# A change to a kernel

A Trainium2 kernel in Tile for eight cores. Each change is traced through the code before it is run; then its result is given, and at the end why.

## The inputs

From the reference program:

~~~python
kernel_name = 'mk_adaln_d1_jaxref_r8_93625d'
~~~

The reference program's inputs, by name, type and shape, before any split over the cores:

~~~text
L0_attn_x: bfloat16 [4, 512, 512]
L0_attn_wq_a: bfloat16 [128, 512]
L0_attn_q_a_ln_w: bfloat16 [128]
L0_attn_wq_b: bfloat16 [4096, 128]
L0_attn_wkv_a: bfloat16 [96, 512]
L0_attn_kv_a_ln_w: bfloat16 [32]
L0_attn_wkv_b: bfloat16 [6144, 32]
L0_attn_wo: bfloat16 [512, 4096]
L0_ffn_w_gate: bfloat16 [1376, 512]
L0_ffn_w_up: bfloat16 [1376, 512]
L0_ffn_w_down: bfloat16 [512, 1376]
L0_c: bfloat16 [4, 512]
L0_wmod: bfloat16 [512, 3072]
~~~

## The kernel

This version passes the check below.

~~~python
import contextlib
import math
import ml_dtypes
import numpy as np
import concourse.bass as bass
import concourse.tile as tile
from concourse import mybir
BF = mybir.dt.bfloat16
F32 = mybir.dt.float32
F16 = mybir.dt.float16
ALU = mybir.AluOpType
AF = mybir.ActivationFunctionType
AX = mybir.AxisListType
P = 128
NCORES = 8
GROUPS = [list(range(8))]
BATCH = ("core_a", "core_b")
ALL = ("core_a", "core_b", "hbm")
SCALE = 128 ** -0.5 * (0.1 * math.log(128.0) + 1.0) ** 2
NEG = -1e30
NI = 1376
IC = 172
def input_shard_spec():
    return {
        "L0_attn_x": (BATCH, None, None),
        "L0_c": (BATCH, None),
        "L0_attn_wq_b": (ALL, None),
        "L0_attn_wkv_b": (ALL, None),
        "L0_attn_wo": (None, ALL),
        "L0_ffn_w_gate": (ALL, None),
        "L0_ffn_w_up": (ALL, None),
        "L0_ffn_w_down": (ALL, None),
    }
def _slots(p):
    return [3 - p, p, 1 - p, 2 - 2 * p]
def _tables():
    dim, base, factor = 64, 10000.0, 128.0
    def corr(r):
        return dim * math.log(1024 / (r * 2 * math.pi)) / (2 * math.log(base))
    low = max(math.floor(corr(32.0)), 0)
    high = min(math.ceil(corr(1.0)), dim - 1)
    hi = high + 0.001 if low == high else float(high)
    ramp = np.clip((np.arange(dim // 2, dtype=np.float32) - low) / (hi - low), 0.0, 1.0)
    keep = 1.0 - ramp
    extra = 1.0 / base ** (np.arange(0, dim, 2, dtype=np.float32) / dim)
    inv = extra / factor * (1.0 - keep) + extra * keep
    f = np.outer(np.arange(512, dtype=np.float32), inv)
    cos, sin = np.cos(f).astype(np.float32), np.sin(f).astype(np.float32)
    tk = np.zeros((2, P, 4, 2, 32), np.float32)
    tq = np.zeros((2, P, 2, 2, 256), np.float32)
    for p in range(2):
        for s, t in enumerate(_slots(p)):
            tk[p, :, s, 0] = cos[t * P:(t + 1) * P]
            tk[p, :, s, 1] = sin[t * P:(t + 1) * P]
            if s < 2:
                c = np.repeat(cos[t * P:(t + 1) * P].T, 4, axis=0)
                d = np.repeat(sin[t * P:(t + 1) * P].T, 4, axis=0)
                for j in range(2):
                    tq[p, :, 0, j, s * P:(s + 1) * P] = c
                    tq[p, :, 1, j, s * P:(s + 1) * P] = d
    cst = np.zeros((P, 448), np.float32)
    cst[:, 0:128] = np.eye(P)
    q, k = np.arange(P)[:, None], np.arange(P)[None, :]
    cst[:, 128:256] = np.where(k <= q, 0.0, NEG)
    cst[:, 320:448] = np.where(k <= q, 0.0, NEG).T
    for i in range(32):
        cst[64 + 2 * i, 256 + i] = 1.0
        cst[64 + 2 * i + 1, 256 + 32 + i] = 1.0
    bf = ml_dtypes.bfloat16
    return (tk.reshape(2 * P, 256), tq.astype(np.float16).reshape(2 * P, 1024), cst.astype(bf),
            np.eye(P, dtype=np.float16))
def kernel(tc: tile.TileContext, ins: dict, outs: list) -> None:
    nc = tc.nc
    out = outs[0]
    x, c, wmod = ins["L0_attn_x"], ins["L0_c"], ins["L0_wmod"]
    wqa, wkva = ins["L0_attn_wq_a"], ins["L0_attn_wkv_a"]
    wqb, wkvb, wo = ins["L0_attn_wq_b"], ins["L0_attn_wkv_b"], ins["L0_attn_wo"]
    wg, wu, wd = ins["L0_ffn_w_gate"], ins["L0_ffn_w_up"], ins["L0_ffn_w_down"]
    tk_np, tq_np, cst_np, idh_np = _tables()
    tk_d = nc.inline_tensor(tk_np, name="tabk")
    tq_d = nc.inline_tensor(tq_np, name="tabq")
    cst_d = nc.inline_tensor(cst_np, name="tabc")
    idh_d = nc.inline_tensor(idh_np, name="tabi")
    par = nc.partition_id() % 2
    with contextlib.ExitStack() as ctx:
        wp = ctx.enter_context(tc.sbuf_pool(name="w", bufs=1))
        work = ctx.enter_context(tc.sbuf_pool(name="work", bufs=3))
        pmm = ctx.enter_context(tc.psum_pool(name="pmm", bufs=3))
        pst = ctx.enter_context(tc.psum_pool(name="pst", bufs=3))
        pac = ctx.enter_context(tc.psum_pool(name="pac", bufs=2))
        def mm(shape, dt=F32):
            return pmm.tile(shape, dt, tag="mm", name="mm")
        def st(shape, dt=F32):
            return pst.tile(shape, dt, tag="st", name="st")
        def ac(shape, dt=F32):
            return pac.tile(shape, dt, tag="acc", name="acc")
        def W(shape, dt, name):
            return wp.tile(shape, dt, name=name)
        xs = W([P, 4, 512], BF, "xs")
        cst = W([P, 448], BF, "cst")
        idh = W([P, P], F16, "idh")
        wqkv = W([P, 2, 512], BF, "wqkv")
        cT = W([P, 4], BF, "cT")
        wmt = {}
        wmp = ctx.enter_context(tc.sbuf_pool(name="wmp", bufs=4))
        one = ctx.enter_context(tc.sbuf_pool(name="one", bufs=1))
        def load_wm(i, eng):
            wmt[i] = wmp.tile([P, 4, 512], BF, tag="wm", name="wm")
            eng.dma_start(out=wmt[i][:], in_=wmv[:, :, 512 * i:512 * i + 512])
        wmv = wmod[:, :].rearrange("(k p) n -> p k n", p=P)
        wq_sb = W([P, 4, 128], BF, "wq_sb")
        wk_sb = W([64, 4, 32], BF, "wk_sb")
        wv_sb = W([P, 4, 32], BF, "wv_sb")
        kvb = wkvb[:, :].rearrange("(h d) r -> d h r", d=192)
        tk = W([P, 4, 64], F32, "tk")
        tq = W([P, 2, 512], F16, "tq")
        qlwB = W([P, P], BF, "qlwB")
        kvw = W([P, 32], BF, "kvw")
        wo_sb = W([P, 4, 512], BF, "wo_sb")
        wgu = W([86, 2, 2, 512], BF, "wgu")
        wd_sb = W([64, NI], BF, "wd_sb")
        offs = [(3 - par), par, (1 - par), (2 - par * 2)]
        load_wm(1, nc.sync)
        nc.scalar.dma_start(out=cT[:], in_=c[0, :].rearrange("(k p) -> p k", p=P))
        nc.scalar.dma_start(out=cst[:], in_=cst_d[:, :])
        for s in range(4):
            nc.sync.dma_start(out=xs[:, s, :], in_=x[0, bass.ds(offs[s] * P, P), :])
        load_wm(0, nc.sync)
        nc.scalar.dma_start(out=wqkv[:, 0, :], in_=wqa[:, :])
        nc.scalar.dma_start(out=wqkv[0:96, 1, :], in_=wkva[:, :])
        nc.scalar.dma_start(out=wq_sb[:], in_=wqb[:, :].rearrange("(h d) q -> d h q", d=P))
        nc.scalar.dma_start(out=wk_sb[:], in_=kvb[0:64])
        nc.gpsimd.dma_start(out=idh[:], in_=idh_d[:, :])
        nc.gpsimd.dma_start(out=qlwB[:], in_=ins["L0_attn_q_a_ln_w"][:].rearrange("(o r) -> o r", o=1).broadcast_to([P, P]))
        nc.gpsimd.dma_start(out=kvw[:], in_=ins["L0_attn_kv_a_ln_w"][:].rearrange("(o r) -> o r", o=1).broadcast_to([P, 32]))
        nc.sync.dma_start(out=tq[:].rearrange("p a b -> p (a b)"), in_=tq_d[bass.ds(par * P, P), :])
        nc.sync.dma_start(out=tk[:].rearrange("p a b -> p (a b)"), in_=tk_d[bass.ds(par * P, P), :])
        warm = W([P, 1], F32, "warm")
        nc.vector.memset(warm[:], 0.0)
        nc.scalar.activation(warm[:], warm[:], AF.Exp)
        ident = cst[:, 0:128]
        maskn = cst[:, 128:256]
        maskT = cst[:, 320:448]
        ones32 = W([P, P], F32, "ones32")
        nc.gpsimd.memset(ones32[:], 1.0)
        eps5 = W([P, 1], F32, "eps5")
        nc.vector.memset(eps5[:], 1e-5)
        ones16 = W([P, P], F16, "ones16")
        nc.gpsimd.memset(ones16[:], 1.0)
        nmx = [W([P, P], F16, f"nmx{i}") for i in range(2)]
        for t in nmx:
            nc.gpsimd.memset(t[:], 0.0)
        early = tc.manual_schedule(engines={mybir.EngineType.Pool})
        early.__enter__()
        e = W([P, 4], F32, "silu_e")
        nc.scalar.activation(e[:], cT[:], AF.Exp, scale=-1.0)
        nc.vector.tensor_scalar(e[:], e[:], 1.0, None, ALU.add)
        nc.vector.reciprocal(e[:], e[:])
        nc.vector.tensor_tensor(e[:], cT[:], e[:], ALU.mult)
        scH = W([P, 2, 4], BF, "scH")
        nc.vector.tensor_copy(scH[:, 0], e[:])
        nc.vector.tensor_tensor(scH[:, 1], e[:], scH[:, 0], ALU.subtract)
        def modcol(i):
            ps = mm([P, 4])
            for m in range(4):
                for k in range(8):
                    nc.tensor.matmul(ps[:, m:m + 1], wmt[i][:, k % 4, P * m:P * (m + 1)], scH[:, k // 4, k % 4:k % 4 + 1],
                                     start=(k == 0), stop=(k == 7))
            return ps
        wT = W([P, 4, 224], BF, "wT")
        ps = mm([P, 4, 96], BF)
        for k in range(4):
            nc.tensor.transpose(ps[:, k, :], wqkv[0:96, 1, P * k:P * (k + 1)], ident[0:96, 0:96])
        nc.scalar.copy(wT[:, :, 0:96], ps[:])
        ps = mm([P, 4, 128], BF)
        for k in range(4):
            nc.tensor.transpose(ps[:, k, :], wqkv[:, 0, P * k:P * (k + 1)], ident)
        nc.scalar.copy(wT[:, :, 96:224], ps[:])
        mv = W([P, 4, 2], F32, "mv")
        xT = W([P, 4, 512], BF, "xT")
        for s in range(4):
            bs = work.tile([P, 6], F32, tag="bs", name="bs")
            nc.vector.bn_stats(bs[:], xs[:, s, :])
            nc.vector.bn_aggr(mv[:, s, :], bs[:])
            ps = mm([P, 4, P], BF)
            for k in range(4):
                nc.tensor.transpose(ps[:, k, :], xs[:, s, P * k:P * (k + 1)], ident)
            nc.scalar.copy(xT[:, :, P * s:P * (s + 1)], ps[:])
        wcat = W([P, 3, 32, 4], F16, "wcat")
        ps = mm([P, 4, 32])
        ps2 = mm([P, 2, 4, 32])
        for h in range(4):
            nc.tensor.matmul(ps[:, h, :], wq_sb[0:64, h, :], wk_sb[:, h, :], start=True, stop=True)
        for h in range(4):
            nc.tensor.matmul(ps2[:, :, h, :], wq_sb[64:128, h, :], cst[64:128, 256:320], start=True, stop=True)
        nc.scalar.copy(wcat[:, 0].rearrange("p r h -> p h r"), ps[:])
        nc.vector.tensor_copy(wcat[:, 1:3].rearrange("p j r h -> p j h r"), ps2[:])
        wq_all = W([P, 8, 384], F16, "wq_all")
        with tc.collective(replica_groups=GROUPS, shared_outs=[wq_all[:]], sems=1) as cc:
            inc = cc.remote_dma_broadcast_einops(wq_all[:], wcat[:].rearrange("p j r h -> p (j r h)"), remote_sem=cc.sems[0], repeat="R p f -> S p R f")
            cc.wait_inc(cc.sems[0], inc, acquire=[wq_all[:]])
        nc.gpsimd.dma_start(out=wgu[:, 0], in_=wg[:, :].rearrange("(a p) n -> p a n", p=86))
        nc.gpsimd.dma_start(out=wgu[:, 1], in_=wu[:, :].rearrange("(a p) n -> p a n", p=86))
        nc.gpsimd.dma_start(out=wd_sb[:], in_=wd[:, :])
        nc.gpsimd.dma_start(out=wv_sb[:], in_=kvb[64:192])
        nc.gpsimd.dma_start(out=wo_sb[:], in_=wo[:, :].rearrange("(b p) n -> p b n", p=P))
        for i in (2, 5, 3, 4):
            load_wm(i, nc.gpsimd)
        ca = W([P, 4], F32, "ca")
        sca = W([P, 4, 2], F16, "sca")
        ps = modcol(1)
        nc.vector.tensor_scalar(ca[:], ps[:], 1.0, None, ALU.add)
        wS = W([P, 4, 224], F16, "wS")
        for k in range(4):
            nc.vector.tensor_scalar(wS[:, k, :], wT[:, k, :], ca[:, k:k + 1], None, ALU.mult)
        nc.vector.tensor_scalar(sca[:, :, 0], ca[:], -1.0, None, ALU.mult)
        v5 = W([P, 4], F32, "v5")
        nc.vector.tensor_scalar(v5[:], mv[:, :, 1], 1e-5, None, ALU.add)
        ep = W([P, 4], F32, "ep")
        nc.vector.tensor_scalar(ep[:], v5[:], 1e-6, None, ALU.mult)
        stt = W([P, 4, 2], F16, "stt")
        nc.vector.tensor_copy(stt[:, :, 0], mv[:, :, 0])
        r1 = W([P, 4], F32, "r1")
        sd = W([P, 4], F32, "sd")
        nc.scalar.activation(sd[:], mv[:, :, 1], AF.Sqrt, bias=eps5[:])
        nc.vector.reciprocal(r1[:], sd[:])
        nc.vector.tensor_copy(stt[:, :, 1], sd[:])
        nc.vector.tensor_tensor(tk[:], tk[:], r1[:].unsqueeze(2).to_broadcast([P, 4, 64]), ALU.mult)
        augT = W([2, 4, P], F16, "augT")
        ps = mm([2, 4, P], F16)
        for s in range(4):
            nc.tensor.transpose(ps[:, s, :], stt[:, s, :], idh[:])
        nc.vector.tensor_copy(augT[:], ps[:])
        psq = st([P, 2, P])
        psk = st([P, 4, 96])
        parts = [(psq[:, s, :], s, 96, 224) for s in range(2)] + [(psk[:, s, :], s, 0, 96) for s in range(4)]
        for dst, s, lo, hi in parts:
            for k in range(4):
                nc.tensor.matmul(dst, xT[:, k, P * s:P * (s + 1)], wS[:, k, lo:hi], start=(k == 0 and s == 0), stop=False, skip_group_check=True)
        ps = modcol(0)
        nc.vector.tensor_copy(sca[:, :, 1], ps[:])
        augW = W([2, 224], F16, "augW")
        ps = mm([2, 224])
        for k in range(4):
            nc.tensor.matmul(ps[:], sca[:, k, :], wT[:, k, :], start=(k == 0), stop=(k == 3))
        nc.vector.tensor_copy(augW[:], ps[:])
        for dst, s, lo, hi in parts:
            nc.tensor.matmul(dst, augT[:, s, :], augW[:, lo:hi], start=False, stop=True, skip_group_check=True)
        rr = W([P, 6], F32, "rr")
        junk = W([P, 3, P], F32, "junk")
        ss = W([P, 6], F32, "ss")
        jk4 = junk[:, 2].rearrange("p (s r) -> p s r", r=32)
        for s in range(2):
            nc.scalar.activation(junk[:, s], psq[:, s, :], AF.Square, accum_out=ss[:, s:s + 1])
        nc.scalar.activation(jk4, psk[:, :, 0:32], AF.Square)
        nc.vector.tensor_reduce(ss[:, 2:6], jk4, AX.X, ALU.add)
        nc.vector.scalar_tensor_tensor(rr[:, 0:2], ss[:, 0:2], 1.0 / 128, ep[:, 0:2], ALU.mult, ALU.add)
        nc.vector.scalar_tensor_tensor(rr[:, 2:6], ss[:, 2:6], 1.0 / 32, ep[:], ALU.mult, ALU.add)
        rs6 = W([P, 6], F32, "rs6")
        nc.scalar.activation(rs6[:], rr[:], AF.Sqrt)
        nc.vector.reciprocal(rr[:], rs6[:])
        nc.scalar.activation(warm[:], rs6[:, 0:1], AF.Exp, scale=-1.0)
        qn = W([P, 2, P], F16, "qn")
        qlT = W([P, 256], F16, "qlT")
        ps = mm([P, 2, P], F16)
        for s in range(2):
            nc.vector.scalar_tensor_tensor(qn[:, s, :], psq[:, s, :], rr[:, s:s + 1], qlwB[:], ALU.mult, ALU.mult)
            nc.tensor.transpose(ps[:, s, :], qn[:, s, :], idh[:])
        nc.vector.tensor_copy(qlT[:], ps[:].rearrange("p a b -> p (a b)"))
        Q = wp.tile([P, 32, 256], F16, tag="Qo", name="Q")
        def qproj(g):
            p1 = mm([P, 2, 256])
            for j in range(2):
                nc.tensor.matmul(p1[:, j, :], wq_all[:, g, P * (j + 1):P * (j + 2)], qlT[:], start=True, stop=True)
            ab = work.tile([P, 3, 256], F16, tag="ab", name="ab")
            nc.scalar.copy(ab[:, 0:2], p1[:])
            p2 = mm([P, 256])
            nc.tensor.matmul(p2[:], wq_all[:, g, 0:P], qlT[:], start=True, stop=True)
            nc.scalar.copy(ab[:, 2], p2[:])
            nc.sync.dma_start(out=Q[0:32, 4 * g:4 * g + 4, :], in_=ab[:, 2, :])
            u = work.tile([P, 2, 256], F16, tag="u", name="u")
            v = work.tile([P, 2, 256], F16, tag="v", name="v")
            nc.vector.tensor_tensor(u[:].rearrange("p a b -> p (a b)"), ab[:, 0:2].rearrange("p a b -> p (a b)"), tq[:, 0, :], ALU.mult)
            nc.vector.tensor_tensor(v[:].rearrange("p a b -> p (a b)"), ab[:, 0:2].rearrange("p a b -> p (a b)"), tq[:, 1, :], ALU.mult)
            rp = work.tile([P, 2, 256], F16, tag="rp", name="rp")
            nc.vector.tensor_tensor(rp[:, 0], u[:, 0], v[:, 1], ALU.subtract)
            nc.sync.dma_start(out=Q[32:64, 4 * g:4 * g + 4, :], in_=rp[:, 0, :])
            nc.vector.tensor_tensor(rp[:, 1], u[:, 1], v[:, 0], ALU.add)
            nc.sync.dma_start(out=Q[64:96, 4 * g:4 * g + 4, :], in_=rp[:, 1, :])
        qproj(0)
        kvaug = W([P, 4, 33], F16, "kvaug")
        kcat = W([P, 4, 97], F16, "kcat")
        nc.gpsimd.memset(kvaug[:, :, 32:33], 1.0)
        nc.gpsimd.memset(kcat[:, :, 96:97], 1.0)
        tkv = tk[:].rearrange("p s (a f) -> p s a f", a=2)
        kpe = psk[:, :, 32:96].rearrange("p s (f t) -> p s f t", t=2)
        ra = W([P, 4, 4, 32], F32, "ra")
        nc.vector.tensor_tensor(ra[:, 0], kpe[:, :, :, 0], tkv[:, :, 0, :], ALU.mult)
        nc.vector.tensor_tensor(ra[:, 1], kpe[:, :, :, 1], tkv[:, :, 1, :], ALU.mult)
        nc.vector.tensor_tensor(ra[:, 2], kpe[:, :, :, 1], tkv[:, :, 0, :], ALU.mult)
        nc.vector.tensor_tensor(ra[:, 3], kpe[:, :, :, 0], tkv[:, :, 1, :], ALU.mult)
        nc.vector.tensor_tensor(kcat[:, :, 32:64], ra[:, 0], ra[:, 1], ALU.subtract)
        nc.vector.tensor_tensor(kcat[:, :, 64:96], ra[:, 2], ra[:, 3], ALU.add)
        for s in range(4):
            nc.vector.scalar_tensor_tensor(kvaug[:, s, 0:32], psk[:, s, 0:32], rr[:, 2 + s:3 + s], kvw[:], ALU.mult, ALU.mult)
        nc.vector.tensor_copy(kcat[:, :, 0:32], kvaug[:, :, 0:32])
        KT = W([97, 4, P], F16, "KT")
        ps = mm([97, 4, P], F16)
        for s in range(4):
            nc.tensor.transpose(ps[:, s, :], kcat[:, s, :], idh[:])
        nc.scalar.copy(KT[:], ps[:])
        early.__exit__(None, None, None)
        O = W([P, 2, 32, 32], F16, "O")
        OT = W([P, 8, 256], F16, "OT")
        held = {}
        def s_items(g):
            nm = nmx[g % 2]
            nv = nm[:, 0:8].rearrange("p (h t) -> p h t", t=2)
            def one_head(h):
                ps = mm([P, 384])
                H = 4 * g + h
                nc.tensor.matmul(ps[:], Q[0:96, H, 0:P], KT[0:96, 0:3, :].rearrange("p a b -> p (a b)"), start=True, stop=False, skip_group_check=True)
                nc.tensor.matmul(ps[:, 0:P], ident, maskn, start=False, stop=True, skip_group_check=True)
                nc.vector.tensor_reduce(nv[:, h, 0:1], ps[:], AX.X, ALU.max, negate=True)
            def second():
                ps = mm([P, 4, P])
                for h in range(4):
                    nc.tensor.matmul(ps[:, h, :], Q[0:96, 4 * g + h, P:256], KT[0:96, 1, :], start=(h == 0), stop=False, skip_group_check=True)
                nc.tensor.matmul(ps[:], ident, maskn.unsqueeze(1).to_broadcast([P, 4, P]), start=False, stop=True, skip_group_check=True)
                nc.vector.tensor_reduce(nv[:, :, 1], ps[:], AX.X, ALU.max, negate=True)
            def last():
                ps = mm([P, 4, P])
                for h in range(4):
                    nc.tensor.matmul(ps[:, h, :], Q[0:96, 4 * g + h, bass.ds(par * P, P)], KT[0:96, 3, :], start=True, stop=True, skip_group_check=True)
                mw = work.tile([P, 4, 1], F16, tag="mw", name="mw")
                nc.vector.tensor_reduce(mw[:, :, 0], ps[:], AX.X, ALU.max, negate=True)
                nc.vector.tensor_tensor(nv[:, :, bass.ds(par, 1)], nv[:, :, bass.ds(par, 1)], mw[:], ALU.min)
            return [lambda h=h: one_head(h) for h in range(4)] + [second, last]
        def nm_row(g):
            pt = ac([P, P], F16)
            nc.tensor.transpose(pt[:], nmx[g % 2][:], idh[:])
            nT = work.tile([8, P], F16, tag="nT", name="nT")
            nc.scalar.copy(nT[:], pt[0:8, :])
            nc.sync.dma_start(out=Q[96:97, 4 * g:4 * g + 4, :], in_=nT[:])
        def e_items(g):
            G = slice(4 * g, 4 * g + 4)
            e0 = work.tile([P, 4, P], F16, tag="e0", name="e0")
            e1 = work.tile([P, 4, 2, P], F16, tag="e1", name="e1")
            e2 = work.tile([P, 4, P], F16, tag="e2", name="e2")
            e3 = work.tile([P, 4, P], F16, tag="e3", name="e3")
            held[g] = (e0, e1, e2, e3)
            def diag():
                p = st([P, 512])
                nc.tensor.matmul(p[:], KT[:, 0, :], Q[0:97, G, 0:P], start=True, stop=False)
                nc.tensor.matmul(p[:], ident, maskT.unsqueeze(1).to_broadcast([P, 4, P]), start=False, stop=True)
                nc.scalar.activation(e0[:].rearrange("p a b -> p (a b)"), p[:], AF.Exp, scale=SCALE)
            def full():
                p = st([P, 512])
                nc.tensor.matmul(p[:], KT[:, 2, :], Q[0:97, G, 0:P], start=True, stop=True)
                nc.scalar.activation(e2[:].rearrange("p a b -> p (a b)"), p[:], AF.Exp, scale=SCALE)
            def both(j):
                p = st([P, 512])
                nc.tensor.matmul(p[:], KT[:, 1, :], Q[0:97, 4 * g + 2 * j:4 * g + 2 * j + 2, :], start=True, stop=False)
                nc.tensor.matmul(p[:].rearrange("p (h t q) -> p h t q", h=2, t=2)[:, :, 1, :], ident, maskT.unsqueeze(1).to_broadcast([P, 2, P]), start=False, stop=True)
                nc.scalar.activation(e1[:, 2 * j:2 * j + 2].rearrange("p a b c -> p (a b c)"), p[:], AF.Exp, scale=SCALE)
            def last():
                p = st([P, 512])
                nc.tensor.matmul(p[:], KT[:, 3, :], Q[0:97, G, bass.ds(par * P, P)], start=True, stop=True)
                nc.scalar.activation(e3[:].rearrange("p a b -> p (a b)"), p[:], AF.Exp, scale=SCALE)
            return [diag, full, lambda: both(0), lambda: both(1), last]
        def avp(g):
            e0, e1, e2, e3 = held.pop(g)
            acc = ac([P, 4, 2, 33])
            for h in range(4):
                nc.tensor.matmul(acc[:, h, bass.ds(par, 1), :], e3[:, h, :], kvaug[:, 3, :], start=True, stop=False, skip_group_check=True)
                nc.tensor.matmul(acc[:, h, 0, :], e0[:, h, :], kvaug[:, 0, :], start=False, stop=False, skip_group_check=True)
                nc.tensor.matmul(acc[:, h, 0, :], e1[:, h, 0, :], kvaug[:, 1, :], start=False, stop=False, skip_group_check=True)
                nc.tensor.matmul(acc[:, h, 0, :], e2[:, h, :], kvaug[:, 2, :], start=False, stop=False, skip_group_check=True)
                nc.tensor.matmul(acc[:, h, 1, :], e1[:, h, 1, :], kvaug[:, 1, :], start=False, stop=True, skip_group_check=True)
            av = acc[:].rearrange("p h t r -> p t h r")
            rec = work.tile([P, 2, 4, 1], F32, tag="rec", name="rec")
            nc.vector.reciprocal(rec[:], av[:, :, :, 32:33])
            nc.vector.tensor_tensor(O[:, :, 4 * g:4 * g + 4, :], av[:, :, :, 0:32], rec[:].to_broadcast([P, 2, 4, 32]), ALU.mult)
        def o_t(g):
            pt = ac([P, 2, P], F16)
            for t in range(2):
                nc.tensor.transpose(pt[:, t, :], O[:, t, 4 * g:4 * g + 4, :].rearrange("p a b -> p (a b)"), idh[:])
            nc.scalar.copy(OT[:, g, :], pt[:].rearrange("p a b -> p (a b)"))
        asum = W([P, 4], F32, "asum")
        aall = W([P, 8, 4], F32, "aall")
        scl = W([P, 4], F32, "scl")
        thr = W([P, 2, 4], F32, "thr")
        s3 = W([P, 1], F32, "s3")
        wvo_all = W([P, 8, 512], F16, "wvo_all")
        tgu = W([P, 2, 4, IC], BF, "tgu")
        td = W([P, 11, 64], BF, "td")
        gu_all = W([P, 2, 4, 8, IC], BF, "gu_all")
        d_all = W([P, 8, 704], BF, "d_all")
        def prep_sums():
            nc.gpsimd.memset(asum[:], 0.0)
            jk = one.tile([86, NI], BF, tag="g1", name="jk")
            nc.scalar.activation(jk[:, 0:1024], wgu[:, 0].rearrange("p a n -> p (a n)"), AF.Abs, accum_out=asum[0:86, 0:1])
            nc.scalar.activation(jk[:, 0:1024], wgu[:, 1].rearrange("p a n -> p (a n)"), AF.Abs, accum_out=asum[0:86, 1:2])
            nc.scalar.activation(jk[0:64, :], wd_sb[:], AF.Abs, accum_out=asum[0:64, 2:3])
            with tc.collective(replica_groups=GROUPS, shared_outs=[aall[:]], sems=1, stream="a") as cc:
                inc = cc.remote_dma_broadcast_einops(aall[:], asum[:], remote_sem=cc.sems[0], repeat="R p f -> S p R f")
                cc.wait_inc(cc.sems[0], inc, acquire=[aall[:]])
        def prep_thr():
            ps = ac([P, 8, 4])
            nc.tensor.matmul(ps[:].rearrange("p a b -> p (a b)"), ones32[:], aall[:].rearrange("p a b -> p (a b)"), start=True, stop=True)
            nc.vector.tensor_reduce(scl[:], ps[:].rearrange("p a b -> p b a"), AX.X, ALU.add)
            nc.vector.tensor_scalar(scl[:], scl[:], 1.0 / (NI * 512), None, ALU.mult)
            nc.vector.tensor_scalar(thr[:, 0], scl[:], 1e-5, 0.5, ALU.add, ALU.mult)
            nc.vector.tensor_scalar(thr[:, 1], thr[:, 0], -1.0, None, ALU.mult)
            nc.vector.tensor_tensor(s3[:], scl[:, 0:1], scl[:, 1:2], ALU.mult)
            nc.vector.tensor_tensor(s3[:], s3[:], scl[:, 2:3], ALU.mult)
            nc.vector.tensor_scalar(s3[:], s3[:], -1.0, None, ALU.mult)
        qts = {}
        def prep_quant(i):
            n, f = (86, 1024) if i < 2 else (64, NI)
            src = wgu[:, i].rearrange("p a n -> p (a n)") if i < 2 else wd_sb[:]
            qt = W([86, NI], BF, f"qt{i}")
            g1 = one.tile([86, NI], BF, tag="g1", name="g1")
            eng = nc.gpsimd if i < 2 else nc.vector
            eng.tensor_scalar(g1[0:n, 0:f], src, thr[0:n, 0, i:i + 1], None, ALU.is_gt)
            eng.tensor_scalar(qt[0:n, 0:f], src, thr[0:n, 1, i:i + 1], None, ALU.is_lt)
            eng.tensor_tensor(qt[0:n, 0:f], qt[0:n, 0:f], g1[0:n, 0:f], ALU.subtract)
            qts[i] = qt
        def prep_qT(i):
            qt = qts[i]
            if i < 2:
                ps = ac([P, 4, IC], BF)
                for k in range(4):
                    for a in range(2):
                        nc.tensor.transpose(ps[:, k, 86 * a:86 * a + 86], qt[:, 512 * a + P * k:512 * a + P * (k + 1)], ident[0:86, 0:86])
                nc.scalar.copy(tgu[:, i], ps[:])
            else:
                ps = ac([P, 11, 64], BF)
                for k in range(11):
                    m = min(P, NI - P * k)
                    nc.tensor.transpose(ps[0:m, k, :], qt[0:64, P * k:P * k + m], ident[0:64, 0:64])
                nc.gpsimd.memset(td[:, 10, :], 0.0)
                nc.scalar.copy(td[:, 0:10, :], ps[:, 0:10, :])
                nc.scalar.copy(td[0:96, 10, :], ps[0:96, 10, :])
        def prep_gather():
            for i in range(2):
                with tc.collective(replica_groups=GROUPS, shared_outs=[gu_all[:, i]], sems=1, stream=f"g{i}") as cc:
                    inc = cc.remote_dma_broadcast_einops(gu_all[:, i], tgu[:, i], remote_sem=cc.sems[0], repeat="R p b i -> S p b R i")
                    cc.wait_inc(cc.sems[0], inc, acquire=[gu_all[:, i]])
            with tc.collective(replica_groups=GROUPS, shared_outs=[d_all[:]], sems=1, stream="d") as cc:
                inc = cc.remote_dma_broadcast_einops(d_all[:], td[:].rearrange("p a b -> p (a b)"), remote_sem=cc.sems[0], repeat="R p f -> S p R f")
                cc.wait_inc(cc.sems[0], inc, acquire=[d_all[:]])
        wvo = W([P, 512], F16, "wvo")
        def prep_wvo():
            woT = W([P, 4, 512], BF, "woT")
            for h in range(4):
                ps = ac([P, 4, P], BF)
                for b in range(4):
                    nc.tensor.transpose(ps[:, b, :], wo_sb[:, b, P * h:P * (h + 1)], ident)
                nc.scalar.copy(woT[:, h, :], ps[:].rearrange("p a b -> p (a b)"))
            ps = ac([P, 512])
            for h in range(4):
                nc.tensor.matmul(ps[32 * h:32 * h + 32, :], wv_sb[:, h, :], woT[:, h, :], start=True, stop=True)
            nc.scalar.copy(wvo[:], ps[:])
        def prep_wvo_gather():
            with tc.collective(replica_groups=GROUPS, shared_outs=[wvo_all[:]], sems=1, stream="v") as cc:
                inc = cc.remote_dma_broadcast_einops(wvo_all[:], wvo[:], remote_sem=cc.sems[0], repeat="R p f -> S p R f")
                cc.wait_inc(cc.sems[0], inc, acquire=[wvo_all[:]])
        ga16 = W([P, 512], F16, "ga16")
        gbs = W([P, 512], F32, "gbs")
        sb_ = W([P, 4], F32, "sb")
        cb = W([P, 4], F32, "cb")
        def gate(i, dst):
            ps = modcol(i)
            ab = work.tile([P, 4], F32, tag="gab", name="gab")
            m = work.tile([P, 4], F32, tag="gm", name="gm")
            nc.vector.tensor_scalar(m[:], ps[:], 0.0, 2.0, ALU.is_ge, ALU.mult)
            nc.vector.scalar_tensor_tensor(ab[:], m[:], -1.0, ps[:], ALU.add, ALU.mult)
            nc.vector.tensor_scalar(ab[:], ab[:], 0.25, None, ALU.max)
            nc.vector.scalar_tensor_tensor(ab[:], m[:], -1.0, ab[:], ALU.add, ALU.mult)
            ps = ac([P, 512])
            for k in range(4):
                dg = work.tile([P, P], F16, tag="dg", name="dg")
                nc.vector.tensor_scalar(dg[:], idh[:], ab[:, k:k + 1], None, ALU.mult)
                nc.tensor.matmul(ps[:, P * k:P * (k + 1)], ones16[:], dg[:], start=(k == 0), stop=(k == 3), skip_group_check=True)
            nc.scalar.copy(dst[:], ps[:])
        def prep_sc():
            nc.vector.tensor_copy(sb_[:], modcol(3)[:])
            nc.vector.tensor_scalar(cb[:], modcol(4)[:], 1.0, None, ALU.add)
        def fold_ga():
            for g in range(8):
                nc.gpsimd.tensor_tensor(wvo_all[:, g, :], wvo_all[:, g, :], ga16[:], ALU.mult)
        def scale_gb():
            nc.gpsimd.tensor_scalar(gbs[:], gbs[:], s3[:], None, ALU.mult)
        x1 = W([P, 2, 512], F32, "x1")
        pwo = []
        def wo_part(lo, hi):
            if not pwo:
                pwo.extend([mm([P, 512]), mm([P, 512])])
            for t in range(2):
                for g in range(lo, hi):
                    nc.tensor.matmul(pwo[t][:], OT[:, g, t * P:t * P + P], wvo_all[:, g, :], start=(g == 0), stop=(g == 7))
        fill = {0: [prep_sums], 1: [prep_thr, lambda: prep_quant(0), lambda: prep_quant(1), prep_wvo],
                2: [prep_wvo_gather, lambda: gate(2, ga16)], 3: [lambda: gate(5, gbs), fold_ga, prep_sc],
                4: [lambda: prep_quant(2)],
                5: [lambda: prep_qT(0), lambda: prep_qT(1)], 6: [lambda: prep_qT(2), prep_gather, scale_gb],
                8: [lambda: wo_part(0, 5)], 9: [lambda: wo_part(5, 7)], 10: [lambda: wo_part(7, 8)]}
        with tc.manual_schedule(engines={mybir.EngineType.PE, mybir.EngineType.Pool}):
            qproj(1)
            for g in range(11):
                S = s_items(g) if g < 8 else []
                E = e_items(g - 2) if 0 <= g - 2 < 8 else []
                order = S[0:2]
                if 0 <= g - 1 < 8:
                    order.append(lambda: nm_row(g - 1))
                order += E[0:1]
                if 0 <= g - 3 < 8:
                    order.append(lambda: avp(g - 3))
                order += S[2:3] + E[1:2] + S[3:4] + E[2:3]
                if g + 2 < 8:
                    order.append(lambda: qproj(g + 2))
                order += S[4:5] + E[3:4]
                if 0 <= g - 3 < 8:
                    order.append(lambda: o_t(g - 3))
                order += S[5:6] + E[4:5]
                order += fill.get(g, [])
                for f in order:
                    f()
        h2T = W([P, 4, 256], F16, "h2T")
        nc.scalar.activation(warm[:], OT[:, 7, 0:1], AF.Square)
        nc.scalar.activation(warm[:], warm[:], AF.Sqrt)
        for t in range(2):
            nc.vector.tensor_tensor(x1[:, t, :], pwo[t][:], xs[:, t, :], ALU.add)
            bs = work.tile([P, 6], F32, tag="bs", name="bs")
            m2 = work.tile([P, 2], F32, tag="m2", name="m2")
            nc.vector.bn_stats(bs[:], x1[:, t, :])
            nc.vector.bn_aggr(m2[:], bs[:])
            rs = work.tile([P, 1], F32, tag="rs", name="rs")
            nc.scalar.activation(rs[:], m2[:, 1:2], AF.Sqrt, bias=eps5[:])
            nc.vector.reciprocal(rs[:], rs[:])
            xn2 = work.tile([P, 512], F16, tag="xn2", name="xn2")
            nc.vector.tensor_scalar(xn2[:], x1[:, t, :], m2[:, 0:1], rs[:], ALU.subtract, ALU.mult)
            ps = mm([P, 4, P], F16)
            for k in range(4):
                nc.tensor.transpose(ps[:, k, :], xn2[:, P * k:P * (k + 1)], idh[:])
            for k in range(4):
                if k % 2:
                    nc.scalar.activation(h2T[:, k, t * P:t * P + P], ps[:, k, :], AF.Identity, bias=sb_[:, k:k + 1], scale=cb[:, k:k + 1])
                else:
                    nc.vector.tensor_scalar(h2T[:, k, t * P:t * P + P], ps[:, k, :], cb[:, k:k + 1], sb_[:, k:k + 1], ALU.mult, ALU.add)
        inter = W([P, 2, 12, P], BF, "inter")
        guf = [gu_all[:, i].rearrange("p b r i -> p b (r i)") for i in range(2)]
        dv = d_all[:].rearrange("p r (k o) -> p k r o", o=64)
        ob = W([P, 2, 512], BF, "ob")
        oall = wp.tile([P, 2, 8, 512], BF, tag="Qo", name="oall")
        def gateup(t):
            T = slice(t * P, t * P + P)
            for i in range(6):
                ps = st([P, 2, 2, P])
                n = P if i < 5 else 96
                cs = 2 if i < 5 else 1
                for a in range(cs):
                    c0 = P * (2 * i + a)
                    for j in range(2):
                        for k in range(4):
                            nc.tensor.matmul(ps[0:n, j, a, :], guf[j][:, k, c0:c0 + n], h2T[:, k, T], start=(k == 0), stop=(k == 3))
                gs = work.tile([P, 2, P], BF, tag="gs", name="gs")
                nc.scalar.copy(gs[0:n, 0:cs], ps[0:n, 0, 0:cs])
                nc.vector.tensor_tensor(inter[0:n, t, 2 * i:2 * i + cs, :], ps[0:n, 1, 0:cs], gs[0:n, 0:cs], ALU.mult)
        def down(t):
            ps = mm([P, 8, 64])
            for i in range(11):
                n = min(P, NI - P * i)
                nc.tensor.matmul(ps[:], inter[0:n, t, i, :], dv[0:n, i], start=(i == 0), stop=(i == 10))
            tmp = work.tile([P, 512], F32, tag="tmp", name="tmp")
            nc.vector.tensor_tensor(tmp[:], ps[:].rearrange("p a b -> p (a b)"), gbs[:], ALU.mult)
            nc.vector.tensor_tensor(ob[:, t, :], tmp[:], x1[:, t, :], ALU.add)
        def send(t):
            with tc.collective(replica_groups=GROUPS, shared_outs=[oall[:, t]], sems=1, stream=f"o{t}") as cc:
                inc = cc.remote_dma_broadcast_einops(oall[:, t], ob[:, t], remote_sem=cc.sems[0], repeat="R p f -> S p R f")
                cc.wait_inc(cc.sems[0], inc, acquire=[oall[:, t]])
            ov = oall[:, t].rearrange("p (b q) d -> p b q d", q=2)
            for q in range(2):
                T = _slots(q)[t]
                eng = nc.sync if q == 0 else nc.scalar
                eng.dma_start(out=out[:, T * P:(T + 1) * P, :].rearrange("b p d -> p b d"), in_=ov[:, :, q, :])
        gateup(0)
        down(0)
        send(0)
        gateup(1)
        down(1)
        send(1)
~~~

## The check

Each version is built for the chip and then run in the instruction-level simulator with its race detector on. The run must end, and the outputs must be finite and agree with the reference within bounds. A version can fail by a data race, a semaphore race, a deadlock, NaN or inf, wrong values, a read of memory that it has not written, or a refusal by the build. The simulator fills memory that was never written with NaN and refuses most reads of bytes that still belong to an earlier tile. Tile gives a tile its slot at its first write; tiles of one tag take their slots in the order in which the code first writes them, while other ready work may be reordered; a deadlock over slots is found when the kernel is built.

## Change 1, to the kernel above

~~~diff
--- before.py
+++ after.py
@@ -160,8 +160,8 @@
         scH = W([P, 2, 4], BF, "scH")
         nc.vector.tensor_copy(scH[:, 0], e[:])
         nc.vector.tensor_tensor(scH[:, 1], e[:], scH[:, 0], ALU.subtract)
-        def modcol(i):
-            ps = mm([P, 4])
+        def modcol(i, alloc=mm):
+            ps = alloc([P, 4])
             for m in range(4):
                 for k in range(8):
                     nc.tensor.matmul(ps[:, m:m + 1], wmt[i][:, k % 4, P * m:P * (m + 1)], scH[:, k // 4, k % 4:k % 4 + 1],
@@ -269,12 +269,12 @@
         nc.vector.tensor_copy(qlT[:], ps[:].rearrange("p a b -> p (a b)"))
         Q = wp.tile([P, 32, 256], F16, tag="Qo", name="Q")
         def qproj(g):
-            p1 = mm([P, 2, 256])
+            p1 = st([P, 2, 256])
             for j in range(2):
                 nc.tensor.matmul(p1[:, j, :], wq_all[:, g, P * (j + 1):P * (j + 2)], qlT[:], start=True, stop=True)
             ab = work.tile([P, 3, 256], F16, tag="ab", name="ab")
             nc.scalar.copy(ab[:, 0:2], p1[:])
-            p2 = mm([P, 256])
+            p2 = st([P, 256])
             nc.tensor.matmul(p2[:], wq_all[:, g, 0:P], qlT[:], start=True, stop=True)
             nc.scalar.copy(ab[:, 2], p2[:])
             nc.sync.dma_start(out=Q[0:32, 4 * g:4 * g + 4, :], in_=ab[:, 2, :])
@@ -451,13 +451,13 @@
                 inc = cc.remote_dma_broadcast_einops(d_all[:], td[:].rearrange("p a b -> p (a b)"), remote_sem=cc.sems[0], repeat="R p f -> S p R f")
                 cc.wait_inc(cc.sems[0], inc, acquire=[d_all[:]])
         wvo = W([P, 512], F16, "wvo")
+        woT = W([P, 4, 512], BF, "woT")
+        def prep_woT(h):
+            ps = ac([P, 4, P], BF)
+            for b in range(4):
+                nc.tensor.transpose(ps[:, b, :], wo_sb[:, b, P * h:P * (h + 1)], ident)
+            nc.scalar.copy(woT[:, h, :], ps[:].rearrange("p a b -> p (a b)"))
         def prep_wvo():
-            woT = W([P, 4, 512], BF, "woT")
-            for h in range(4):
-                ps = ac([P, 4, P], BF)
-                for b in range(4):
-                    nc.tensor.transpose(ps[:, b, :], wo_sb[:, b, P * h:P * (h + 1)], ident)
-                nc.scalar.copy(woT[:, h, :], ps[:].rearrange("p a b -> p (a b)"))
             ps = ac([P, 512])
             for h in range(4):
                 nc.tensor.matmul(ps[32 * h:32 * h + 32, :], wv_sb[:, h, :], woT[:, h, :], start=True, stop=True)
@@ -470,23 +470,26 @@
         gbs = W([P, 512], F32, "gbs")
         sb_ = W([P, 4], F32, "sb")
         cb = W([P, 4], F32, "cb")
-        def gate(i, dst):
-            ps = modcol(i)
+        dgs = {}
+        def gate_a(i):
+            ps = modcol(i, ac)
             ab = work.tile([P, 4], F32, tag="gab", name="gab")
             m = work.tile([P, 4], F32, tag="gm", name="gm")
             nc.vector.tensor_scalar(m[:], ps[:], 0.0, 2.0, ALU.is_ge, ALU.mult)
             nc.vector.scalar_tensor_tensor(ab[:], m[:], -1.0, ps[:], ALU.add, ALU.mult)
             nc.vector.tensor_scalar(ab[:], ab[:], 0.25, None, ALU.max)
             nc.vector.scalar_tensor_tensor(ab[:], m[:], -1.0, ab[:], ALU.add, ALU.mult)
+            dg = work.tile([P, 4, P], F16, tag="dg", name="dg")
+            for k in range(4):
+                nc.vector.tensor_scalar(dg[:, k, :], idh[:], ab[:, k:k + 1], None, ALU.mult)
+            dgs[i] = dg
+        def gate_b(i, dst):
             ps = ac([P, 512])
-            for k in range(4):
-                dg = work.tile([P, P], F16, tag="dg", name="dg")
-                nc.vector.tensor_scalar(dg[:], idh[:], ab[:, k:k + 1], None, ALU.mult)
-                nc.tensor.matmul(ps[:, P * k:P * (k + 1)], ones16[:], dg[:], start=(k == 0), stop=(k == 3), skip_group_check=True)
+            nc.tensor.matmul(ps[:], ones16[:], dgs[i][:].rearrange("p a b -> p (a b)"), start=True, stop=True)
             nc.scalar.copy(dst[:], ps[:])
         def prep_sc():
-            nc.vector.tensor_copy(sb_[:], modcol(3)[:])
-            nc.vector.tensor_scalar(cb[:], modcol(4)[:], 1.0, None, ALU.add)
+            nc.vector.tensor_copy(sb_[:], modcol(3, ac)[:])
+            nc.vector.tensor_scalar(cb[:], modcol(4, ac)[:], 1.0, None, ALU.add)
         def fold_ga():
             for g in range(8):
                 nc.gpsimd.tensor_tensor(wvo_all[:, g, :], wvo_all[:, g, :], ga16[:], ALU.mult)
@@ -500,32 +503,38 @@
             for t in range(2):
                 for g in range(lo, hi):
                     nc.tensor.matmul(pwo[t][:], OT[:, g, t * P:t * P + P], wvo_all[:, g, :], start=(g == 0), stop=(g == 7))
-        fill = {0: [prep_sums], 1: [prep_thr, lambda: prep_quant(0), lambda: prep_quant(1), prep_wvo],
-                2: [prep_wvo_gather, lambda: gate(2, ga16)], 3: [lambda: gate(5, gbs), fold_ga, prep_sc],
-                4: [lambda: prep_quant(2)],
-                5: [lambda: prep_qT(0), lambda: prep_qT(1)], 6: [lambda: prep_qT(2), prep_gather, scale_gb],
-                8: [lambda: wo_part(0, 5)], 9: [lambda: wo_part(5, 7)], 10: [lambda: wo_part(7, 8)]}
+        def L(f, *a):
+            return lambda: f(*a)
+        fill = {0: [prep_sums, L(prep_woT, 0), L(prep_woT, 1)],
+                1: [prep_thr, L(prep_quant, 0), L(prep_quant, 1), L(prep_woT, 2), L(prep_woT, 3)],
+                2: [prep_wvo, prep_wvo_gather, L(gate_a, 2)],
+                3: [L(gate_b, 2, ga16), L(gate_a, 5)],
+                4: [L(gate_b, 5, gbs), fold_ga, L(prep_quant, 2)],
+                5: [prep_sc, L(prep_qT, 0)], 6: [L(prep_qT, 1), L(prep_qT, 2), prep_gather, scale_gb]}
         with tc.manual_schedule(engines={mybir.EngineType.PE, mybir.EngineType.Pool}):
             qproj(1)
-            for g in range(11):
-                S = s_items(g) if g < 8 else []
-                E = e_items(g - 2) if 0 <= g - 2 < 8 else []
-                order = S[0:2]
-                if 0 <= g - 1 < 8:
-                    order.append(lambda: nm_row(g - 1))
-                order += E[0:1]
-                if 0 <= g - 3 < 8:
-                    order.append(lambda: avp(g - 3))
-                order += S[2:3] + E[1:2] + S[3:4] + E[2:3]
+            for g in range(8):
+                S = s_items(g)
+                E = e_items(g - 2) if g >= 2 else [L(int)] * 5
+                F = fill.get(g, [])
+                order = [S[0], E[0], S[1]]
+                if g >= 3:
+                    order.append(L(avp, g - 3))
+                order += [E[1], S[2]]
+                if g >= 4:
+                    order.append(L(o_t, g - 4))
+                order += [E[2], S[3]]
+                if g >= 1:
+                    order.append(L(nm_row, g - 1))
                 if g + 2 < 8:
-                    order.append(lambda: qproj(g + 2))
-                order += S[4:5] + E[3:4]
-                if 0 <= g - 3 < 8:
-                    order.append(lambda: o_t(g - 3))
-                order += S[5:6] + E[4:5]
-                order += fill.get(g, [])
+                    order.append(L(qproj, g + 2))
+                order += [S[4], E[3]] + F[0::2] + [S[5], E[4]] + F[1::2]
                 for f in order:
                     f()
+            E = e_items(6)
+            for f in [E[0], L(avp, 5), E[1], L(nm_row, 7), L(o_t, 4), E[2], E[3], E[4], L(wo_part, 0, 5), L(avp, 6), L(o_t, 5)] + e_items(7) + [
+                      L(o_t, 6), L(wo_part, 5, 7), L(avp, 7), L(o_t, 7), L(wo_part, 7, 8)]:
+                f()
         h2T = W([P, 4, 256], F16, "h2T")
         nc.scalar.activation(warm[:], OT[:, 7, 0:1], AF.Square)
         nc.scalar.activation(warm[:], warm[:], AF.Sqrt)
~~~

### Trace

1. Hunks in order.
 - `modcol(i, alloc=mm)`: the PSUM pool becomes selectable (tag "mm" or "acc").
 - `qproj`: `p1` and `p2` move from tag "mm" to tag "st" (3 banks).
 - `prep_woT(h)` is split out of `prep_wvo`; `woT` is created at outer level; each call takes one "acc" bank.
 - `gate` becomes `gate_a` (modcol in "acc", four column-scaled identities in one `dg` of [128,4,128]) and `gate_b` (one matmul of N=512 into "acc").
 - `prep_sc` uses "acc".
 - `fill` is redistributed over g=0..6, helper `L` is added, and the main loop runs g=0..7 with a new order, `F[0::2]` before `S[5], E[4]` and `F[1::2]` after them.
 - A tail list runs e_items(6), e_items(7), avp 5..7, o_t 4..7 and wo_part.

2. `qproj` in "st". At qproj(0), `psq` and `psk` are still live, so `p1` takes the third slot. `p2` needs another. `nc.scalar.copy(ab[:, 0:2], p1[:])` is the only reader of `p1` and does not depend on `p2`, so that slot comes free. `p1` is 2×256×4 = 2048 bytes, one bank; `p2` is 1024. `psk` is read later by the `ra` products and `kvaug`, none of which needs a "st" slot. In the loop, the E items hold "st" until `AF.Exp` on ScalarE, with no wait back on PE. No cycle appears.

3. "acc" with 2 slots. Users: nm_row, avp, o_t, prep_thr, prep_woT, prep_wvo, prep_qT, gate_a, gate_b, prep_sc. Could one call hold two of them while asking for a third? `gate_a` holds one (`ps`), read by the two VectorE ops on `ps[:]`. `prep_sc` takes two in turn, each read by one VectorE op. Every bank is drained by ACT or DVE without later PE work, so PE order cannot block itself here.

4. `gate_b`. The moving operand is `dgs[i][:]` viewed as [128, 512] F16, the output 512 fp32, exactly one bank. Column block k is the sum over partitions of ones16 times diag(ab column k), which is what the four separate matmuls gave. gate_a(2) runs at g=2 (index 2, even half), gate_b(2) at g=3 (index 0), gate_a(5) at g=3 (index 1), gate_b(5) at g=4 (index 0). Each `dgs` entry exists before use, and `dg` has 3 slots for 2 tiles. Legal and ordered.

5. S and E order. `nm_row(g-1)` now follows S[3] of trip g. It reads `nmx[(g-1)%2]`, finished in trip g-1, while trip g writes the other buffer. Does E in trip g need a row 96 not yet written? E(g-2) needs nm_row(g-2), run in trip g-1. Trip 2: E(0) uses nm_row(0) from trip 1. Trip 7: E(5) uses nm_row(5) from trip 6. In the tail E(6) uses nm_row(6) from trip 7, and nm_row(7) stands before e_items(7). The ordering holds.

6. avp and o_t. Trip 3 runs avp(0) with `held[0]` set in trip 2. Trip 4 runs o_t(0) after avp(0) of trip 3. Trip 7 does avp(4) and o_t(3). The tail does avp(5), o_t(4), then wo_part(0,5), which reads OT groups 0..4: all transposed by then. wo_part(5,7) comes after o_t(5) and o_t(6); wo_part(7,8) after o_t(7). e_items(7) is evaluated when the tail list is built, before avp(5) pops, yet its tiles are only named there and take slots at first write; the live e sets are 5, 6, 7, three slots for three, and set 5 is released by avp(5) earlier on PE.

7. `L(int)` evaluates `int()`, returning 0 and emitting nothing. `E` has five entries for g<2, so indices 0..4 exist.

8. The interleaving of F needs a run by hand, because `F[0::2]` and `F[1::2]` change the listed order.
 - g=0: [prep_sums, woT0, woT1] runs as prep_sums, woT1, then woT0. Independent.
 - g=1: [thr, q0, q1, woT2, woT3] runs as thr, q1, woT3, then q0, woT2. thr is first; q0 and q1 share `g1` (one slot) but either order is sound.
 - g=2: prep_wvo, gate_a(2), then prep_wvo_gather. `wvo` is written before it is sent; all four woT quarters came earlier.
 - g=4: gate_b(5), quant(2), then fold_ga. `ga16` came from g=3, `wvo_all` from g=2.
 - g=5: prep_sc, then qT(0).
 - g=6: `[L(prep_qT, 1), L(prep_qT, 2), prep_gather, scale_gb]` has even half prep_qT(1), prep_gather and odd half prep_qT(2), scale_gb.

9. Does trip 6 put the gather ahead of the writes to `td`? `order += [S[4], E[3]] + F[0::2] + [S[5], E[4]] + F[1::2]` emits prep_qT(1), prep_gather, S[5], E[4], prep_qT(2), scale_gb. prep_gather contains `remote_dma_broadcast_einops(d_all[:], td[:].rearrange(...))`, a read of all of `td`, [128, 704] BF. The only writers of `td` are in prep_qT(2): `nc.gpsimd.memset(td[:, 10, :], 0.0)` and the two `nc.scalar.copy(td[...], ps[...])`. No line elsewhere writes it.

10. Could Tile put the writes first? Dependencies follow program order: a read traced before the write gets a write-after-read edge, so the later copies wait for the broadcast rather than feed it. The Pool queue is also under manual_schedule, with the memset of `td` after the collective. So the broadcast sends 11×64 columns that nothing wrote. `td` is a bufs=1 tile with its own name and no slot before its first write, so no earlier contents are available either. The gate/up half is sound: tgu[:,0] came in g=5 and tgu[:,1] just before.

11. Remaining place: `mm` in the tail. `pwo` takes two of three "mm" slots in wo_part(0,5), after all S items have been emitted; no further "mm" use occurs before `x1` reads them. `modcol` no longer uses "mm" in the loop. No fault there.

12. Weighing. Scheduling, slots and the new gate closed. The one fault is certain on every schedule and on every core: `d_all` is fed from `td` before prep_qT(2) fills it. The expected first failure is a read of never-written memory at that broadcast. A refusal by the builder over a tile with no slot is a lesser possibility, and NaN in the output would only follow the unwritten read.

Verdict before the run: it reads memory that it has not written, or goes out of bounds (chance of passing: 4 in 100).

### Result

The version read memory that it had not written, or went out of bounds.

~~~text
concourse.bass_interp.WorkerFailure: Worker process crashed during simulation: 1 (exit code 1), 2 (exit code 1), 3 (exit code 1), 4 (exit code 1), 5 (exit code 1), 6 (exit code 1), 7 (exit code 1), 8 (exit code 1)
Worker 1 raised RuntimeError: Attempt to read data for sbuf tensor td_469 (id: 78) accessed memory that's uninitialized
(The other workers' errors are in this exception's `raised`, and on stderr.)
~~~

## Trying a fix

Steps 8 to 10 found this fault. The uninitialized sbuf tensor td_469 is `td`, read by the third collective of `prep_gather`, which the even half of `fill[6]` emits before `prep_qT(2)`. All eight listed workers crashed; the RuntimeError line belongs to worker 1.

~~~diff
--- before.py
+++ after.py
@@ -511,5 +511,5 @@
                 3: [L(gate_b, 2, ga16), L(gate_a, 5)],
                 4: [L(gate_b, 5, gbs), fold_ga, L(prep_quant, 2)],
-                5: [prep_sc, L(prep_qT, 0)], 6: [L(prep_qT, 1), L(prep_qT, 2), prep_gather, scale_gb]}
+                5: [prep_sc, L(prep_qT, 0)], 6: [L(prep_qT, 1), scale_gb, L(prep_qT, 2), prep_gather]}
         with tc.manual_schedule(engines={mybir.EngineType.PE, mybir.EngineType.Pool}):
             qproj(1)
~~~

Trip 6 now emits `prep_qT(1)`, `prep_qT(2)`, S[5], E[4], `scale_gb`, `prep_gather`, so `td` and both halves of `tgu` are written first. The two adjacent transposes use the two "acc" slots, which ScalarE drains without PE. `scale_gb` still follows `gate_b(5)` of trip 4 and `prep_thr`. No space is added. The remaining risk is a second fault, in the later trips or the tail, that the crash hid. Chance of passing: 91 in 100.

The patched version passed the check.

The pass confirms that `td` was the one fault the check found: with both transposes ahead of `prep_gather`, the whole kernel runs and agrees; it was not run on a chip. The patch cures it and keeps the interleaving. It gives up the earlier place of the gate/up broadcasts, now after `S[5], E[4]`, though only `d_all` needed the move. Splitting `prep_gather` would keep them early; that was not tried.

## Why change 1 failed

Tile builds dependencies in the order the code is traced, so a read cannot wait for writes traced later; they wait for it. The emitted order comes from the slices `F[0::2]` and `F[1::2]`, not from the list as written. Before the change `order += fill.get(g, [])` emitted each list whole, which kept `prep_qT(2)` ahead of `prep_gather`.

A chip would be harmed too: each core would push whatever bytes lie in `td`'s place, and `down` would multiply by them (not run).

The trace in hindsight. The forecast was right, and by the real cause. Steps 8 to 10 decided it: the trip-6 split, `td`'s only writers, and the direction of the dependency.

Step 11 is false in "no further "mm" use occurs before `x1` reads them": nothing there breaks, and in the code the next "mm" after `wo_part` is `ps = mm([P, 4, P], F16)` in the tail loop, traced after the t=0 `x1` add but before the t=1 add, which still reads `pwo[1]`. By then the third slot and `pwo[0]`'s are both free for it, so it fits. Step 2 is false too in saying that `psq` is still live at `qproj(0)`: its last reads are the `qn` lines, and `p1`'s matmul reads `qlT`, which is made from `qn`. Only `psk` still holds a "st" slot there, which leaves more room than the step counted, so nothing breaks.

The failing run settles the doubt in step 12 about a build refusal: the program was built and reached simulation. The patched version's pass bears out the slot and ordering closures for the lines it shares with the failing one.

To carry over. When a change replays a hand-ordered work list through strided slices such as `F[0::2]` and `F[1::2]`, write out the emitted order for every trip and check that each producer still precedes its consumer.
